# A change to a kernel

A Trainium2 kernel in raw Bass. Each change is traced through the code before it is run; then its result is given, and at the end why.

## The inputs

From the reference program:

~~~python
kernel_name = 'mk_macaron_d1_jaxref_r8_e6e42c'
~~~

The reference program's inputs, by name, type and shape:

~~~text
L0_attn_x: float32 [32, 256, 128]
L0_attn_norm_w: float32 [128]
L0_attn_in_proj_w: float32 [512, 128]
L0_attn_conv_w: float32 [256, 1, 4]
L0_attn_conv_b: float32 [256]
L0_attn_x_proj_w: float32 [160, 256]
L0_attn_dt_proj_w: float32 [256, 128]
L0_attn_dt_proj_b: float32 [256]
L0_attn_A_log: float32 [256, 16]
L0_attn_D_param: float32 [256]
L0_attn_out_proj_w: float32 [128, 256]
L0_ffn_Wg: float32 [128, 8]
L0_ffn_bg: float32 [8]
L0_ffn_W1: float32 [8, 128, 128]
L0_ffn_b1: float32 [8, 128]
L0_ffn_W2: float32 [8, 128, 128]
L0_ffn_b2: float32 [8, 128]
~~~

## The kernel

This version passes the check below. Parts that the changes do not touch are left out, as marked.

~~~python
from contextlib import ExitStack
import concourse.bass as bass
import numpy as np
from concourse import mybir
F32 = mybir.dt.float32
BF16 = mybir.dt.bfloat16
ALU = mybir.AluOpType
ACT = mybir.ActivationFunctionType
AX_X = mybir.AxisListType.X
P = 128
H = 128
L = 256
NTOK = 32 * L
CH = 2 * L
NB = CH // L
J = CH // P
NCH = NTOK // CH
DI = 256
HF = DI // P
N = 16
SLOTS = N
K = 4
R = 128
E = 8
BIG = 1.0e30
XR = 8
HR = 8
LN_EPS, RMS_EPS = 1e-5, 1e-6
FIRST, LAST = -3, NCH + 1
LOOP0, LOOP1 = 3, NCH - 3
G_SEQ = [("oh_f1", 1, 2), ("oh_f2", 0, -2), ("x1", 1, 1), ("x0", 0, 1), ("z0", 0, 1), ("z1", 1, 1),
         ("dtx", 0, 1), ("out", 1, -1), ("y_f1", 0, 2), ("bc", 1, 1), ("dt0", 0, 1), ("dt1", 0, 1),
         ("ln_f1", 1, 3), ("gate_f1", 1, 3), ("y_f2", 0, -2), ("ln_f2", 1, -1), ("gate_f2", 1, -1),
         ("ln_p", 0, 2)]
G_AT = {name: (bank, off) for name, bank, off in G_SEQ}
UNITS = [0, 1, 2, 1, 2, 2, 1, 2, 2, 1, 2, 0, 0, 0, 0, 0]
assert sum(UNITS) == 2 * E
POOL_C = (2, 4, 6, 8, 10, 12, 14)
DR = 12
DECAYS = [0, 1, 2, 3, 8, 9, 10, 11, 4, 5, 6, 7, 12, 13, 14, 15]
DA_AT = [n if n < DR else n - 8 for n in range(N)]
RB = RC = 4
Q = 4
FRONT = {0: 3, 1: -1}
EXPERT = {0: 2, 1: -2}
def g_uses(i, name):
    bank = G_AT[name][0]
    n = sum(0 <= k + off < NCH for k in range(FIRST, i) for _, b, off in G_SEQ if b == bank)
    for other, b, off in G_SEQ:
# ... lines 50 to 52 left out
G_EACH = [sum(b == bank for _, b, _ in G_SEQ) for bank in range(2)]
class Iteration:
    def __init__(self, i0, turn=None):
        self.i0, self.turn = i0, turn
    def value(self, at_i0, each):
        return at_i0 if self.turn is None else at_i0 + 2 * each * self.turn
    def has(self, off):
        return 0 <= self.i0 + off < NCH
    def wait(self, eng, sem, off, each, k):
        n = each * (self.i0 + off) + k
        if n > 0:
            eng.wait_ge(sem, self.value(n, each))
    def wait_full(self, eng, g_full, name):
        bank = G_AT[name][0]
        eng.wait_ge(g_full[bank], self.value(g_uses(self.i0, name) + 1, G_EACH[bank]))
    def wait_read(self, eng, g_free, name):
        bank = G_AT[name][0]
        eng.wait_ge(g_free[bank], self.value(g_uses(self.i0, name) + 1, G_EACH[bank]))
    def wait_free(self, eng, g_free, name):
        bank, n = G_AT[name][0], g_uses(self.i0, name)
        if n > 0:
            eng.wait_ge(g_free[bank], self.value(n, G_EACH[bank]))
    def before(self):
        return Iteration(self.i0 - 1, self.turn)
    def tiles(self, off, j=0, n=J):
        return bass.ds(self.value(J * (self.i0 + off) + j, J) % (J * XR), n)
def schedule(eng, body):
    for i in range(FIRST, LOOP0):
        body(Iteration(i))
    with eng.Fori(0, (LOOP1 - LOOP0) // 2) as turn:
        body(Iteration(LOOP0, turn))
        body(Iteration(LOOP0 + 1, turn))
    for i in range(LOOP0 + (LOOP1 - LOOP0) // 2 * 2, LAST + 1):
        body(Iteration(i))
def on_pool(n):
    return sum(m in POOL_C for m in range(n))
NP, NV = on_pool(N), N - on_pool(N)
def slot_units(s):
    at = sum(UNITS[:s])
    return [(u // E, u % E) for u in range(at, at + UNITS[s])]
def macaron_kernel(nc, x, winT, wxT, wdtT, woT, norm_w, conv_w, conv_b, dt_b, a_log, d_param,
                   wg, bg, w1, b1, w2, b2, ident, rank, diag, block, bc_dram, out):
    with ExitStack() as ctx:
        def sb(name, shape, dt=F32):
            return ctx.enter_context(nc.sbuf_tensor(name, shape, dt))
        def psum(name, shape):
            return ctx.enter_context(nc.psum_tensor(name, shape, F32))
        def sem(name):
            return ctx.enter_context(nc.semaphore(name))
        X = sb("X", [P, XR * J, H])
        Win = sb("Win", [P, 2 * DI])
        Wx = sb("Wx", [P, HF, R])
        Wbc = sb("Wbc", [P, HF, 2 * N])
        Wdt = sb("Wdt", [P, DI])
        Wo = sb("Wo", [P, HF, H])
        Wn = sb("Wn", [P, 1])
        Wc = sb("Wc", [P, HF, K])
        Bc = sb("Bc", [P, HF])
        Bdt = sb("Bdt", [P, HF])
        A = sb("A", [P, HF, N])
        D = sb("D", [P, HF])
        Dd = sb("Dd", [P, HF, P])
        Wg = sb("Wg", [P, E])
# ... lines 116 to 131 left out
        xn = sb("xn", [P, 2, J, H])
        xnT = sb("xnT", [P, 2, CH])
# ... lines 134 to 140 left out
        xrT = yT
        xp = sb("xp", [P, HF, NB, K - 1 + L])
        xs = sb("xs", [P, 2, HF, NB, L])
        zs = sb("zs", [P, 2, HF, CH])
        sp = sb("sp", [P, HF, CH])
        dt = sb("dt", [P, 2, HF, NB, L])
        dtx = sb("dtx", [P, 2, HF, CH])
# ... lines 148 to 152 left out
        bcT = sb("bcT", [2 * N, CH])
        y2 = sb("y2", [P, HF, CH])
# ... lines 155 to 159 left out
        xr = sp[:, 0, :].rearrange("p (j h) -> p j h", j=J)
        xn_p = sp[:, 1, :].rearrange("p (j h) -> p j h", j=J)
        dxs = y2[:, 0, :]
        G = [psum(f"G{b}", [P, CH]) for b in range(2)]
        PH = [psum(f"PH{k}", [P, CH]) for k in range(2)]
        PY = [psum(f"PY{w}", [P, CH]) for w in range(2)]
        Y = psum("Y", [P, HF, CH])
# ... lines 167 to 172 left out
        x_final = sem("x_final")
        x_out = sem("x_out")
        g_full = [sem(f"g{b}_full") for b in range(2)]
        g_free = [sem(f"g{b}_free") for b in range(2)]
# ... lines 177 to 181 left out
        normed = [sem(f"normed_{w}") for w in names]
        rms_normed = sem("rms_normed")
        residual = sem("residual")
# ... lines 185 to 190 left out
        silu_x = sem("silu_x")
        relu = sem("relu")
        soft = sem("soft")
# ... lines 194 to 207 left out
        gated = sem("gated")
# ... lines 209 to 219 left out
        N_ZERO = 7
        N_SET = 9
# ... lines 222 to 274 left out
        def _(pe):
            pe.wait_ge(set_up, N_SET)
            pe.wait_ge(weights_in, 16 * len(loads))
            def transposes(it, name, src):
                b = G_AT[name][0]
                it.wait_free(pe, g_free, name)
                for j in range(J):
                    last = nc.tensor.transpose(G[b][:, P * j:P * (j + 1)], src(j), Id[:, :])
                last.then_inc(g_full[b], 1)
            def product(it, name, rows, terms, wait=True):
                b = G_AT[name][0]
                it.wait_free(pe, g_free, name)
                for k, (lhsT, rhs) in enumerate(terms):
                    last = nc.tensor.matmul(G[b][0:rows, :], lhsT, rhs, start=k == 0, stop=k == len(terms) - 1)
                last.then_inc(g_full[b], 1)
            def first_product(it, w, e):
                off = EXPERT[w]
                if e == 0:
                    it.wait_read(pe, g_free, f"oh_f{w + 1}")
                if e < 2:
                    if it.has(EXPERT[0]) and w == 1:
                        it.wait(pe, gelu[0], EXPERT[0], E, E)
                    elif it.has(EXPERT[1] - 1) and w == 0:
                        it.wait(pe, gelu[1], EXPERT[1] - 1, E, E)
                    else:
                        it.wait(pe, gelu[w], off, E, 0)
                else:
                    it.wait(pe, gelu[w], off, E, e - 1)
                nc.tensor.matmul(PH[e % 2][:, :], Lm[:, e, :], ohT[:, w, :], start=True, stop=False)
                nc.tensor.matmul(PH[e % 2][:, :], W1[:, e, :], xnT[:, w, :], start=False, stop=True) \
                    .then_inc(pre_act[w], 1)
            def second_product(it, w, e):
                off = EXPERT[w]
                it.wait(pe, gelu[w], off, E, e + 1)
                if e == 0:
                    it.wait(pe, y_copied[w], off, 1, 0)
                    nc.tensor.matmul(PY[w][:, :], b_part[:, 1, :], ohT[:, w, :], start=True, stop=False)
                nc.tensor.matmul(PY[w][:, :], W2[:, e, :], hs[:, e % 2, :], start=False, stop=e == E - 1) \
                    .then_inc(w2_done[w], 1)
            def y_transposes(it, w):
                it.wait(pe, y_copied[w], EXPERT[w], 1, 1)
                transposes(it, f"y_f{w + 1}", lambda j: yT[:, P * j:P * (j + 1)])
            def sum_states(it, off, q):
                if q == 0:
                    it.wait(pe, gated, off, 1, 0)
                    for h in range(HF):
                        nc.tensor.matmul(Y[:, h, :], Dd[:, h, :],
                                         xs[:, (it.i0 + off) % 2, h].rearrange("p b l -> p (b l)"),
                                         start=True, stop=False)
                it.wait(pe, added, off, N // Q, q + 1)
                for h in range(HF):
                    last = nc.tensor.matmul(Y[:, h, :], Id[:, :], pair[:, q % 2, h, :],
                                            start=False, stop=q == N // Q - 1)
                last.then_inc(summed, 1)
            def body(it):
                waiting = []
                def next_unit(units):
                    if units:
                        w, e = units.pop(0)
                        if it.has(EXPERT[w]):
                            first_product(it, w, e)
                            waiting.append((w, e))
                            if len(waiting) > 1:
                                second_product(it, *waiting.pop(0))
                    elif waiting and (not slot_units(s) or waiting[0] == (0, E - 1) and not it.has(EXPERT[1])):
                        second_product(it, *waiting.pop(0))
                for s in range(SLOTS):
                    units = slot_units(s)
                    for w in range(2):
                        if s == 0 and it.has(EXPERT[w]):
                            name = f"oh_f{w + 1}"
                            b = G_AT[name][0]
                            it.wait(pe, gate[w], EXPERT[w], 5, 5)
                            it.wait_free(pe, g_free, name)
                            for j in range(J):
                                last = nc.tensor.transpose(Gb[b][0:3 * E, P * j:P * (j + 1)],
                                                           oh[:, w, j].rearrange("p r e -> p (r e)"), Idb[:, :])
                            last.then_inc(g_full[b], 1)
                    c = (it.i0 + 1) % 2
                    xsc = xs[:, c].rearrange("p h b l -> p h (b l)")
                    next_unit(units)
                    if s == 1 and it.has(1):
                        it.before().wait_read(pe, g_free, "ln_p")
                        product(it, "x1", P, [(Win[:, P:2 * P], xrT[:, :])])
                    if s == 3 and it.has(1):
                        product(it, "z0", P, [(Win[:, 2 * P:3 * P], xrT[:, :])])
                    if s == 6 and it.has(1):
                        it.wait(pe, silu_x, 1, 1, 1)
                        product(it, "dtx", P, [(Wx[:, h, :], xsc[:, h, :]) for h in range(HF)])
                    next_unit(units)
                    if s == 2 and it.has(-1):
                        sum_states(it, -1, N // Q - 1)
                    if s % Q == 2 and s > Q and it.has(0):
                        sum_states(it, 0, s // Q - 1)
                    if s == 1 and it.has(1):
                        product(it, "x0", P, [(Win[:, 0:P], xrT[:, :])])
                    if s == 3 and it.has(1):
                        product(it, "z1", P, [(Win[:, 3 * P:4 * P], xrT[:, :])])
                    if s == 6 and it.has(-1):
                        it.wait(pe, gated, -1, 1, 1)
                        it.wait_free(pe, g_free, "out")
                        for j in range(J):
                            for h in range(HF):
                                last = nc.tensor.matmul(G[1][:, P * j:P * (j + 1)], y2[:, h, P * j:P * (j + 1)],
                                                        Wo[:, h, :], start=h == 0, stop=h == HF - 1)
                        last.then_inc(g_full[1], 1)
                    if s == 7 and it.has(2):
                        y_transposes(it, 0)
                    if s == 8 and it.has(1):
                        product(it, "bc", 2 * N, [(Wbc[:, h, :], xsc[:, h, :]) for h in range(HF)])
                    if s in (9, 10) and it.has(1):
                        h = s - 9
                        it.wait_read(pe, g_free, "dtx")
                        product(it, f"dt{h}", P, [(Wdt[:, P * h:P * (h + 1)], dxs[:, :])])
                    if s == 12 and it.has(-2):
                        y_transposes(it, 1)
                    for w in range(2):
                        if s == (10, 13)[w] and it.has(FRONT[w]):
                            it.wait(pe, normed[w], FRONT[w], 1, 1)
                            transposes(it, f"ln_f{w + 1}", lambda j: xn[:, w, j, :])
                        if s == (12, 14)[w] and it.has(FRONT[w]):
                            name = f"gate_f{w + 1}"
                            b = G_AT[name][0]
                            it.wait_read(pe, g_free, f"ln_f{w + 1}")
                            for j in range(J):
                                last = nc.tensor.matmul(G[b][:, E * j:E * (j + 1)], xnT[:, w, P * j:P * (j + 1)],
                                                        Wg[:, :], start=True, stop=True)
                            last.then_inc(g_full[b], 1)
                    if s == 14 and it.has(2):
                        it.wait(pe, rms_normed, 2, 1, 1)
                        transposes(it, "ln_p", lambda j: xr[:, j, :])
            schedule(pe, body)
        @blk.scalar
        def _(act):
            act.wait_ge(weights_in, 16 * len(loads))
            nc.scalar.activation(A[:, :, :], A[:, :, :], ACT.Exp).then_inc(a_exp, 1)
            act.wait_ge(set_up, N_SET)
            act.wait_ge(zeroed, N_ZERO)
            def copy_out(it, name, dst, rows=P):
                b = G_AT[name][0]
                it.wait_full(act, g_full, name)
                nc.scalar.copy(dst, G[b][0:rows, :]).then_inc(g_free[b], 1)
            def y_copy(it, w):
                off = EXPERT[w]
                it.wait(act, w2_done[w], off, E, E)
                if w == 1 and it.has(2):
                    it.wait_full(act, g_full, "y_f1")
                if w == 0 and it.has(-3):
                    it.before().wait_full(act, g_full, "y_f2")
                if w == 1 and not it.has(2) and it.has(-3):
                    it.before().wait_full(act, g_full, "y_f2")
                if w == 0 and not it.has(-3) and it.has(1):
                    it.before().wait_full(act, g_full, "y_f1")
                nc.scalar.copy(yT[:, :], PY[w][:, :]).then_inc(y_copied[w], 1)
            def decays(it, off, states):
                for n in states:
                    last = n - 8 if n >= DR else max(m for m in range(N) if DA_AT[m] == n)
                    it.wait(act, scan, 0, N, last + 1)
                    for h in range(HF):
                        nc.scalar.activation(dA[:, DA_AT[n], h, :, 1:L], dt[:, (it.i0 + off) % 2, h, :, 1:L], ACT.Exp,
                                             scale=A[:, h, n:n + 1]).then_inc(decay, 1)
            def body(it):
                c = (it.i0 + 1) % 2
                for s in range(SLOTS):
                    for w, e in slot_units(s):
                        if it.has(EXPERT[w]):
                            if e >= 2:
                                it.wait(act, w2_done[w], EXPERT[w], E, e - 1)
                            it.wait(act, pre_act[w], EXPERT[w], E, e + 1)
                            nc.scalar.activation(hs[:, e % 2, :], PH[e % 2][:, :], ACT.Gelu).then_inc(gelu[w], 1)
                            if w == 1 and e == 1 and it.has(EXPERT[0]):
                                y_copy(it, 0)
                    if s == 7 and it.has(EXPERT[0]) and not it.has(EXPERT[1]):
                        y_copy(it, 0)
                    if s == 2 and it.has(1):
                        it.wait(act, conv, 1, 2 * (K - 1), 0)
                        for h in (1, 0):
                            it.wait_full(act, g_full, f"x{h}")
                            src = G[h][:, :].rearrange("p (b l) -> p b l", b=NB)
                            nc.scalar.copy(xp[:, h, :, K - 1:K - 1 + L], src)
                            nc.scalar.activation(xs[:, c, h], src, ACT.Identity, scale=Wc[:, h, K - 1:K],
                                                 bias=Bc[:, h:h + 1]).then_inc(g_free[h], 1)
                    if s == 5 and it.has(1):
                        it.wait(act, gated, -1, 1, 1)
                        for h in range(HF):
                            it.wait_full(act, g_full, f"z{h}")
                            nc.scalar.activation(zs[:, c, h, :], G[h][:, :], ACT.Silu).then_inc(g_free[h], 1)
                        it.wait(act, conv, 1, 2 * (K - 1), 2 * (K - 1))
                        nc.scalar.activation(xs[:, c], xs[:, c], ACT.Silu).then_inc(silu_x, 1)
                    if s == 7 and it.has(1):
                        if it.has(-1):
                            it.wait_full(act, g_full, "out")
                        copy_out(it, "dtx", dxs[:, :])
                    if s == 9 and it.has(1):
                        it.wait(act, bc_stored, 1, 16, 0)
                        it.wait_full(act, g_full, "bc")
                        nc.scalar.copy(bcT[:, :], G[1][0:2 * N, :]).then_inc(g_free[1], 1)
                    if s in (9, 10) and it.has(1):
                        h = s - 9
                        if h == 0:
                            it.wait(act, residual, 1, 1, 1)
                        it.wait_full(act, g_full, f"dt{h}")
                        nc.scalar.activation(dt[:, c, h].rearrange("p b l -> p (b l)"), G[0][:, :], ACT.Relu,
                                             bias=Bdt[:, h:h + 1]).then_inc(relu, 1)
                        nc.scalar.activation(sp[:, h, :], G[0][:, :], ACT.Abs, bias=Bdt[:, h:h + 1]) \
                            .then_inc(g_free[0], 1)
                    if s == 11 and it.has(FRONT[0]):
                        copy_out(it, "ln_f1", xnT[:, 0, :])
                    if s == 11 and it.has(EXPERT[1]):
                        y_copy(it, 1)
                    if s == 11 and it.has(0):
                        decays(it, 0, DECAYS[DR:])
                    if s == 12 and it.has(1):
                        it.wait_read(act, g_free, "dt1")
                        nc.scalar.activation(sp[:, :, :], sp[:, :, :], ACT.Exp, scale=-1.0).then_inc(soft, 1)
                        it.wait(act, soft, 1, 2, 1)
                        nc.scalar.activation(sp[:, :, :], sp[:, :, :], ACT.Ln, bias=1.0).then_inc(soft, 1)
                    if s == 13 and it.has(FRONT[1]):
                        copy_out(it, "ln_f2", xnT[:, 1, :])
                    if s == 13 and it.has(1):
                        it.wait(act, dt_ready, 1, 1, 1)
                    if it.has(1) and s >= 13:
                        decays(it, 1, DECAYS[:DR][4 * (s - 13):4 * (s - 12)])
                    if s == 14 and it.has(2):
                        it.wait_full(act, g_full, "ln_p")
                        nc.scalar.copy(xrT[:, :], G[0][:, :]).then_inc(g_free[0], 1)
            schedule(act, body)
        @blk.vector
        def _(dve):
# ... lines 504 to 512 left out
            nc.vector.tensor_scalar(A[:, :, :], A[:, :, :], -1.0, None, ALU.mult).then_inc(set_up, 1)
            nc.vector.tensor_scalar(Win[:, :], Win[:, :], Wn[:, 0:1], None, ALU.mult).then_inc(set_up, 1)
            nc.vector.tensor_copy(b_part[:, :, :], b_raw[:, :, :]).then_inc(set_up, 1)
            for h in range(HF):
                last = nc.vector.tensor_scalar(Dd[:, h, :], Id[:, :], D[:, h:h + 1], None, ALU.mult)
            last.then_inc(set_up, 1)
            dve.wait_ge(set_up, 4)
            nc.vector.tensor_tensor(b_rest[0:2 * E], b_raw[0:2 * E], b_part[0:2 * E], ALU.subtract).then_inc(set_up, 1)
# ... lines 521 to 531 left out
            def norm_stats(it, w, off):
                if w == 0:
                    dve.wait_ge(set_up, N_SET)
                    it.wait(dve, x_in, off, 16, 16)
                for j in range(J):
                    last = nc.vector.bn_stats(stat[:, w, j, :], X[:, it.tiles(off, j, 1), :])
                last.then_inc(stats[w], 1)
                it.wait(dve, stats[w], off, 1, 1)
                it.wait(dve, scale_ready[w], off, 1, 0)
                nc.vector.tensor_copy(ticket[:, 1:2], ticket[:, 0:1])
                for j in range(J):
                    last = nc.vector.bn_aggr(mv[:, w, j, :], stat[:, w, j, :])
                last.then_inc(moments[w], 1)
            def normalize(it, w, off, dst, scale, done):
                for j in range(J):
                    last = nc.vector.tensor_scalar(dst[:, j:j + 1, :], X[:, it.tiles(off, j, 1), :],
                                                   mv[:, w, j, 0:1], scale[:, j:j + 1], ALU.subtract, ALU.mult)
                last.then_inc(done, 1)
            def state_bx(it, off, n):
                c = (it.i0 + off) % 2
                if n == 0:
                    it.wait(dve, dtx_ready, off, 1, 1)
                it.wait(dve, b_in[n % RB], off, 16 * (N // RB), 16 * (n // RB + 1))
                it.wait(dve, paired, off, N // 2, (n - HR) // 2 + 1)
                nc.vector.tensor_tensor(hb[:, n % HR], dtx[:, c], bs[:, n % RB, None, :].broadcast_to([P, HF, CH]),
                                        ALU.mult).then_inc(bx, 1)
# ... lines 558 to 570 left out
            def convolve(it, k):
                c = (it.i0 + 1) % 2
                for h in (1, 0):
                    if k == 0:
                        it.wait_read(dve, g_free, f"x{h}")
                    else:
                        it.wait(dve, conv, 1, 2 * (K - 1), 2 * k - h)
                    nc.vector.scalar_tensor_tensor(xs[:, c, h], xp[:, h, :, k:k + L], Wc[:, h, k:k + 1],
                                                   xs[:, c, h], ALU.mult, ALU.add).then_inc(conv, 1)
            def one_hot(it, w):
                off, name = FRONT[w], f"gate_f{w + 1}"
                b = G_AT[name][0]
                it.wait_full(dve, g_full, name)
                nc.vector.tensor_tensor(lg[:, w].rearrange("p j e -> p (j e)"), G[b][:, 0:J * E], Bg[:, :],
                                        ALU.add).then_inc(g_free[b], 1)
                it.wait_read(dve, g_free, name)
                nc.vector.tensor_reduce(mx[:, w, 0], lg[:, w], AX_X, ALU.max).then_inc(gate[w], 1)
                it.wait(dve, gate[w], off, 5, 1)
                nc.vector.tensor_tensor(eq[:, w], lg[:, w], mx[:, w, 0, :, None].broadcast_to([P, J, E]),
                                        ALU.is_ge).then_inc(gate[w], 1)
                it.wait(dve, gate[w], off, 5, 2)
                nc.vector.tensor_tensor(eq[:, w], eq[:, w], Rank[:, :].rearrange("p (j e) -> p j e", j=J),
                                        ALU.mult).then_inc(gate[w], 1)
                it.wait(dve, gate[w], off, 5, 3)
                nc.vector.tensor_reduce(mx[:, w, 1], eq[:, w], AX_X, ALU.max).then_inc(gate[w], 1)
                it.wait(dve, gate[w], off, 5, 4)
                nc.vector.tensor_tensor(oh[:, w], eq[:, w, :, None, :].broadcast_to([P, J, 3, E]),
                                        mx[:, w, 1, :, None, None].broadcast_to([P, J, 3, E]),
                                        ALU.is_equal).then_inc(gate[w], 1)
            def one_hot_out(it, w):
                name = f"oh_f{w + 1}"
                b = G_AT[name][0]
                it.wait_full(dve, g_full, name)
                nc.vector.tensor_copy(ohT[:, w, :], Gb[b][0:3 * E, 0:CH]).then_inc(g_free[b], 1)
            def add_to_x(it, name, off, scale):
                b = G_AT[name][0]
                it.wait_full(dve, g_full, name)
                xc = X[:, it.tiles(off), :]
                nc.vector.scalar_tensor_tensor(xc, G[b][:, :].rearrange("p (j h) -> p j h", j=J), scale, xc,
                                               ALU.mult, ALU.add).then_inc(g_free[b], 1)
            def body(it):
                for s in range(SLOTS):
                    if it.has(0):
                        state_scan(it, s)
                        if s < N - 1:
                            state_bx(it, 0, s + 1)
                        state_prod(it, s)
                    for w in range(2):
                        if s == 0 and it.has(EXPERT[w]):
                            one_hot_out(it, w)
                    if s == 3 and it.has(-1):
                        it.wait(dve, summed, -1, N // Q, N // Q)
                        nc.vector.tensor_tensor(y2[:, :, :], Y[:, :, :], zs[:, (it.i0 - 1) % 2], ALU.mult) \
                            .then_inc(gated, 1)
                    if s in (3, 4) and it.has(1):
                        for k in {3: (0,), 4: (1, 2)}[s]:
                            convolve(it, k)
                    if s == 5 and it.has(3):
                        norm_stats(it, 0, 3)
                    if s == 7 and it.has(3):
                        it.wait(dve, scale_ready[0], 3, 1, 1)
                        normalize(it, 0, 3, xn[:, 0], rstd[:, 0], normed[0])
                    if s == 7 and it.has(-1):
                        it.wait(dve, residual, -1, 1, 1)
                        add_to_x(it, "out", -1, 1.0)
                    if s == 8 and it.has(2):
                        add_to_x(it, "y_f1", 2, 0.5)
                    if s == 9 and it.has(-1):
                        dve.wait_ge(set_up, N_SET)
                        it.wait_read(dve, g_free, "out")
                        norm_stats(it, 1, -1)
                    if s == 11 and it.has(2):
                        dve.wait_ge(set_up, N_SET)
                        it.wait_read(dve, g_free, "y_f1")
                        norm_stats(it, 2, 2)
                    if s == 11 and it.has(-1):
                        it.wait(dve, scale_ready[1], -1, 1, 1)
                        normalize(it, 1, -1, xn[:, 1], rstd[:, 1], normed[1])
                    if s == 13 and it.has(-2):
                        add_to_x(it, "y_f2", -2, 0.5)
                    if s == 14 and it.has(-2):
                        it.wait_read(dve, g_free, "y_f2")
                        dve.sem_inc(x_final, 1)
                    if s == 13 and it.has(FRONT[0]):
                        one_hot(it, 0)
                    if s == 13 and it.has(2):
                        it.wait(dve, scale_ready[2], 2, 1, 1)
                        it.wait(dve, dt_ready, 1, 1, 1)
                        normalize(it, 2, 2, xr, rms[:, 1], rms_normed)
                        normalize(it, 2, 2, xn_p, rstd[:, 2], normed[2])
                    if s == N - 1:
                        if it.has(FRONT[1]):
                            one_hot(it, 1)
                        if it.has(1):
                            state_bx(it, 1, 0)
            schedule(dve, body)
        @blk.gpsimd
        def _(pool):
            pool.wait_ge(zeroed, N_ZERO)
            def inverse_root(it, w, off):
                m = 5 if w == 2 else 1
                it.wait(pool, moments[w], off, 1, 1)
                nc.gpsimd.tensor_tensor(vt[:, w, :], mv[:, w, :, 1], eps[:, 0], ALU.add).then_inc(pool_ln[w], 1)
                it.wait(pool, pool_ln[w], off, m, 1)
                it.wait(pool, normed[w], off, 1, 0)
                last = nc.gpsimd.tensor_tensor(rstd[:, w, :], vt[:, w, :], half[:, 0:J], ALU.pow)
                if w < 2:
                    last.then_inc(scale_ready[w], 1)
                    return
                last.then_inc(pool_ln[w], 1)
                it.wait(pool, pool_ln[w], off, m, 2)
                nc.gpsimd.tensor_tensor(vt[:, w, :], rstd[:, w, :], rstd[:, w, :], ALU.mult).then_inc(pool_ln[w], 1)
                it.wait(pool, pool_ln[w], off, m, 3)
                nc.gpsimd.tensor_tensor(vt[:, w, :], vt[:, w, :], mv[:, w, :, 1], ALU.mult).then_inc(pool_ln[w], 1)
                it.wait(pool, pool_ln[w], off, m, 4)
                nc.gpsimd.tensor_tensor(vt[:, w, :], vt[:, w, :], eps[:, 1], ALU.add).then_inc(pool_ln[w], 1)
                it.wait(pool, pool_ln[w], off, m, 5)
                nc.gpsimd.tensor_tensor(rms[:, 0], vt[:, w, :], half[:, 0:J], ALU.pow).then_inc(rms_root, 1)
                it.wait(pool, rms_root, off, 1, 1)
                nc.gpsimd.tensor_tensor(rms[:, 1], rms[:, 0], rstd[:, w, :], ALU.mult).then_inc(scale_ready[w], 1)
            def product_c(it, n):
                it.wait(pool, c_in[n % RC], 0, 16 * (N // RC), 16 * (n // RC + 1))
                it.wait(pool, scan, 0, N, n + 1)
                nc.gpsimd.tensor_tensor(hb[:, n % HR], hb[:, n % HR], cs[:, n % RC, None, :].broadcast_to([P, HF, CH]),
                                        ALU.mult).then_inc(prod_p, 1)
            def add_pair(it, off, q):
                dst = 2 if q % 2 else q // 2 % 2
                it.wait(pool, prod, off, NV, 2 * q + 2 - on_pool(2 * q + 2))
                it.wait(pool, prod_p, off, NP, on_pool(2 * q + 2))
                if q % 2 == 0:
                    it.wait(pool, summed, off, N // Q, q // 2 - 1)
                a = 2 * q % HR
                nc.gpsimd.tensor_tensor(pair[:, dst], hb[:, a], hb[:, a + 1], ALU.add).then_inc(paired, 1)
            def add_four(it, off, q):
                it.wait(pool, paired, off, N // 2, 2 * q + 2)
                nc.gpsimd.tensor_tensor(pair[:, q % 2], pair[:, q % 2], pair[:, 2], ALU.add).then_inc(added, 1)
            def body(it):
                c = (it.i0 + 1) % 2
                for s in range(SLOTS):
                    if s == 0 and it.has(-1):
                        add_pair(it, -1, N // 2 - 1)
                        add_four(it, -1, N // Q - 1)
                    if s == 0 and it.has(1):
                        it.wait(pool, normed[2], 1, 1, 1)
                        xc = X[:, it.tiles(1), :]
                        nc.gpsimd.tensor_tensor(xc, xc, xn_p, ALU.add).then_inc(residual, 1)
                    if s % 2 == 0 and s > 0 and it.has(0):
                        add_pair(it, 0, s // 2 - 1)
                        if s % Q == 0:
                            add_four(it, 0, s // Q - 1)
                    if s in POOL_C and it.has(0):
                        product_c(it, s)
                    if s == 6 and it.has(3):
                        inverse_root(it, 0, 3)
                    if s == 10 and it.has(-1):
                        inverse_root(it, 1, -1)
                    if s == 12 and it.has(2):
                        inverse_root(it, 2, 2)
                    if s == 12 and it.has(1):
                        it.wait(pool, soft, 1, 2, 2)
                        d = dt[:, c].rearrange("p h b l -> p h (b l)")
                        nc.gpsimd.tensor_tensor(d, d, sp[:, :, :], ALU.add).then_inc(dt_ready, 1)
                    if s == 13 and it.has(1):
                        it.wait(pool, dt_ready, 1, 1, 1)
                        it.wait(pool, bx, -1, N, N)
                        nc.gpsimd.tensor_tensor(dtx[:, c], d, xs[:, c].rearrange("p h b l -> p h (b l)"),
                                                ALU.mult).then_inc(dtx_ready, 1)
            rms_root = ctx.enter_context(nc.semaphore("rms_root"))
            schedule(pool, body)
def kernel(**inputs):
# ... lines 741 to 745 left out
    def halves(a):
        return flat(a.reshape(HF, P).T)
    rank = np.tile(np.arange(E, 0, -1, dtype=np.float32), (P, J))
# ... lines 749 to 754 left out
    arrays = {
# ... lines 756 to 762 left out
        "wg": flat(v["L0_ffn_Wg"]), "bg": flat(np.tile(v["L0_ffn_bg"], (P, J))),
# ... lines 764 to 770 left out
    args = [nc.dram_tensor(f"in_{k}", a.shape, mybir.dt.from_np(a.dtype), kind="ExternalInput").ap()
            for k, a in arrays.items()]
    out = nc.dram_tensor("out_0", (NTOK, H), F32, kind="ExternalOutput").ap()
    bc_dram = nc.dram_tensor("bc_rows", (2, 2 * N, CH), F32, kind="Internal").ap()
# ... lines 775 to 778 left out
~~~

## The check

Each version is built for the chip and then run in the instruction-level simulator with its race detector on. The run must end, and the outputs must be finite and agree with the reference within bounds. A version can fail by a data race, a semaphore race, a deadlock, NaN or inf, wrong values, a read of memory that it has not written, or a refusal by the build. The simulator fills memory that was never written with NaN and refuses most reads of bytes that still belong to an earlier tile. The race detector takes semaphore waits and drains, with what follows from them, as order. Queue order serves between TensorE's matmuls and transposes, except in the row-tile case below; on another engine it does not order a compute instruction's write after an earlier compute instruction's read, whatever the distance. It also counts as data races, when nothing orders them, two engines on one PSUM bank and 32-partition quadrant, reads included; two matmuls from different row tiles of one tiling mode into one bank and quadrant; and two Pool instructions in which different Q7 cores both read or both write the same 16 partitions, the cores being counted from each operand's start partition. A wait on an engine's compute instruction covers its earlier compute instructions. Most reads of SBUF or PSUM bytes last written under another tensor's name are refused, padding included.

## Change 1, to the kernel above

~~~diff
--- before.py
+++ after.py
@@ -28,11 +28,21 @@
 LN_EPS, RMS_EPS = 1e-5, 1e-6
 FIRST, LAST = -3, NCH + 1
 LOOP0, LOOP1 = 3, NCH - 3
-G_SEQ = [("oh_f1", 1, 2), ("oh_f2", 0, -2), ("x1", 1, 1), ("x0", 0, 1), ("z0", 0, 1), ("z1", 1, 1),
-         ("dtx", 0, 1), ("out", 1, -1), ("y_f1", 0, 2), ("bc", 1, 1), ("dt0", 0, 1), ("dt1", 0, 1),
-         ("ln_f1", 1, 3), ("gate_f1", 1, 3), ("y_f2", 0, -2), ("ln_f2", 1, -1), ("gate_f2", 1, -1),
-         ("ln_p", 0, 2)]
+STAGES = [("oh_f1", 2, 1, 0, -1), ("oh_f2", -2, 0, 0, -1),
+          ("x1", 1, 1, 1, 0), ("x0", 1, 0, 1, 1), ("z0", 1, 0, 3, 0), ("z1", 1, 1, 3, 1),
+          ("dtx", 1, 0, 6, 0), ("out", -1, 1, 6, 1), ("y_f1", 2, 0, 7, 1), ("bc", 1, 1, 8, 1),
+          ("dt0", 1, 0, 9, 1), ("dt1", 1, 0, 10, 1), ("y_f2", -2, 0, 12, 1),
+          ("ln_f1", 3, 1, 10, 1), ("gate_f1", 3, 1, 12, 1), ("ln_f2", -1, 1, 13, 1), ("gate_f2", -1, 1, 14, 1),
+          ("ln_p", 2, 0, 14, 1)]
+PE_AT = {name: at for name, _, _, *at in STAGES}
+G_SEQ = [(name, bank, off) for name, off, bank, _, _ in sorted(STAGES, key=lambda stage: stage[3:])]
 G_AT = {name: (bank, off) for name, bank, off in G_SEQ}
+ACT_AT = {"taps": 2, "silu": 5, "dtx": 7, "bc": 9, "dt0": 9, "dt1": 10, "ln_f1": 11, "y_f1": 7, "y_f2": 11,
+          "late_decays": 11, "soft": 12, "ln_f2": 13, "decays": 13, "ln_p": 14}
+DVE_AT = {"gated": 3, "tap0": 3, "tap12": 4, "stats_f1": 5, "norm_f1": 7, "out": 7, "y_f1": 8, "stats_f2": 9,
+          "stats_p": 11, "norm_f2": 11, "y_f2": 13, "x_final": 14, "gate_f1": 13, "norm_p": 13, "gate_f2": 15}
+SUMS, LAST_SUM = (6, 10, 14), 2
+POOL_AT = {"residual": 0, "root_f1": 6, "root_f2": 10, "root_p": 12, "dt": 12, "dtx": 13}
 UNITS = [0, 1, 2, 1, 2, 2, 1, 2, 2, 1, 2, 0, 0, 0, 0, 0]
 assert sum(UNITS) == 2 * E
 POOL_C = (2, 4, 6, 8, 10, 12, 14)
@@ -326,6 +336,56 @@
                     last = nc.tensor.matmul(Y[:, h, :], Id[:, :], pair[:, q % 2, h, :],
                                             start=False, stop=q == N // Q - 1)
                 last.then_inc(summed, 1)
+            def stages(it, c, xsc, s, place):
+                def now(name):
+                    return PE_AT[name] == [s, place] and it.has(G_AT[name][1])
+                if now("x1"):
+                    it.before().wait_read(pe, g_free, "ln_p")
+                    product(it, "x1", P, [(Win[:, P:2 * P], xrT[:, :])])
+                if now("x0"):
+                    product(it, "x0", P, [(Win[:, 0:P], xrT[:, :])])
+                if now("z0"):
+                    product(it, "z0", P, [(Win[:, 2 * P:3 * P], xrT[:, :])])
+                if now("z1"):
+                    product(it, "z1", P, [(Win[:, 3 * P:4 * P], xrT[:, :])])
+                if now("dtx"):
+                    it.wait(pe, silu_x, 1, 1, 1)
+                    product(it, "dtx", P, [(Wx[:, h, :], xsc[:, h, :]) for h in range(HF)])
+                if now("out"):
+                    it.wait(pe, gated, -1, 1, 1)
+                    it.wait_free(pe, g_free, "out")
+                    b = G_AT["out"][0]
+                    for j in range(J):
+                        for h in range(HF):
+                            last = nc.tensor.matmul(G[b][:, P * j:P * (j + 1)], y2[:, h, P * j:P * (j + 1)],
+                                                    Wo[:, h, :], start=h == 0, stop=h == HF - 1)
+                    last.then_inc(g_full[b], 1)
+                if now("y_f1"):
+                    y_transposes(it, 0)
+                if now("bc"):
+                    product(it, "bc", 2 * N, [(Wbc[:, h, :], xsc[:, h, :]) for h in range(HF)])
+                for h in range(HF):
+                    if now(f"dt{h}"):
+                        it.wait_read(pe, g_free, "dtx")
+                        product(it, f"dt{h}", P, [(Wdt[:, P * h:P * (h + 1)], dxs[:, :])])
+                if now("y_f2"):
+                    y_transposes(it, 1)
+                for w in range(2):
+                    if now(f"ln_f{w + 1}"):
+                        it.wait(pe, normed[w], FRONT[w], 1, 1)
+                        transposes(it, f"ln_f{w + 1}", lambda j: xn[:, w, j, :])
+                    if now(f"gate_f{w + 1}"):
+                        name = f"gate_f{w + 1}"
+                        b = G_AT[name][0]
+                        it.wait_read(pe, g_free, f"ln_f{w + 1}")
+                        it.wait_free(pe, g_free, name)
+                        for j in range(J):
+                            last = nc.tensor.matmul(G[b][:, E * j:E * (j + 1)], xnT[:, w, P * j:P * (j + 1)],
+                                                    Wg[:, :], start=True, stop=True)
+                        last.then_inc(g_full[b], 1)
+                if now("ln_p"):
+                    it.wait(pe, rms_normed, 2, 1, 1)
+                    transposes(it, "ln_p", lambda j: xr[:, j, :])
             def body(it):
                 waiting = []
                 def next_unit(units):
@@ -353,56 +413,13 @@
                     c = (it.i0 + 1) % 2
                     xsc = xs[:, c].rearrange("p h b l -> p h (b l)")
                     next_unit(units)
-                    if s == 1 and it.has(1):
-                        it.before().wait_read(pe, g_free, "ln_p")
-                        product(it, "x1", P, [(Win[:, P:2 * P], xrT[:, :])])
-                    if s == 3 and it.has(1):
-                        product(it, "z0", P, [(Win[:, 2 * P:3 * P], xrT[:, :])])
-                    if s == 6 and it.has(1):
-                        it.wait(pe, silu_x, 1, 1, 1)
-                        product(it, "dtx", P, [(Wx[:, h, :], xsc[:, h, :]) for h in range(HF)])
+                    stages(it, c, xsc, s, 0)
                     next_unit(units)
-                    if s == 2 and it.has(-1):
+                    if s == LAST_SUM and it.has(-1):
                         sum_states(it, -1, N // Q - 1)
-                    if s % Q == 2 and s > Q and it.has(0):
-                        sum_states(it, 0, s // Q - 1)
-                    if s == 1 and it.has(1):
-                        product(it, "x0", P, [(Win[:, 0:P], xrT[:, :])])
-                    if s == 3 and it.has(1):
-                        product(it, "z1", P, [(Win[:, 3 * P:4 * P], xrT[:, :])])
-                    if s == 6 and it.has(-1):
-                        it.wait(pe, gated, -1, 1, 1)
-                        it.wait_free(pe, g_free, "out")
-                        for j in range(J):
-                            for h in range(HF):
-                                last = nc.tensor.matmul(G[1][:, P * j:P * (j + 1)], y2[:, h, P * j:P * (j + 1)],
-                                                        Wo[:, h, :], start=h == 0, stop=h == HF - 1)
-                        last.then_inc(g_full[1], 1)
-                    if s == 7 and it.has(2):
-                        y_transposes(it, 0)
-                    if s == 8 and it.has(1):
-                        product(it, "bc", 2 * N, [(Wbc[:, h, :], xsc[:, h, :]) for h in range(HF)])
-                    if s in (9, 10) and it.has(1):
-                        h = s - 9
-                        it.wait_read(pe, g_free, "dtx")
-                        product(it, f"dt{h}", P, [(Wdt[:, P * h:P * (h + 1)], dxs[:, :])])
-                    if s == 12 and it.has(-2):
-                        y_transposes(it, 1)
-                    for w in range(2):
-                        if s == (10, 13)[w] and it.has(FRONT[w]):
-                            it.wait(pe, normed[w], FRONT[w], 1, 1)
-                            transposes(it, f"ln_f{w + 1}", lambda j: xn[:, w, j, :])
-                        if s == (12, 14)[w] and it.has(FRONT[w]):
-                            name = f"gate_f{w + 1}"
-                            b = G_AT[name][0]
-                            it.wait_read(pe, g_free, f"ln_f{w + 1}")
-                            for j in range(J):
-                                last = nc.tensor.matmul(G[b][:, E * j:E * (j + 1)], xnT[:, w, P * j:P * (j + 1)],
-                                                        Wg[:, :], start=True, stop=True)
-                            last.then_inc(g_full[b], 1)
-                    if s == 14 and it.has(2):
-                        it.wait(pe, rms_normed, 2, 1, 1)
-                        transposes(it, "ln_p", lambda j: xr[:, j, :])
+                    if s in SUMS and it.has(0):
+                        sum_states(it, 0, SUMS.index(s))
+                    stages(it, c, xsc, s, 1)
             schedule(pe, body)
         @blk.scalar
         def _(act):
@@ -442,62 +459,62 @@
                                 it.wait(act, w2_done[w], EXPERT[w], E, e - 1)
                             it.wait(act, pre_act[w], EXPERT[w], E, e + 1)
                             nc.scalar.activation(hs[:, e % 2, :], PH[e % 2][:, :], ACT.Gelu).then_inc(gelu[w], 1)
-                            if w == 1 and e == 1 and it.has(EXPERT[0]):
-                                y_copy(it, 0)
-                    if s == 7 and it.has(EXPERT[0]) and not it.has(EXPERT[1]):
+                    if s == ACT_AT["y_f1"] and it.has(EXPERT[0]):
                         y_copy(it, 0)
-                    if s == 2 and it.has(1):
+                    if s == ACT_AT["taps"] and it.has(1):
                         it.wait(act, conv, 1, 2 * (K - 1), 0)
                         for h in (1, 0):
+                            b = G_AT[f"x{h}"][0]
                             it.wait_full(act, g_full, f"x{h}")
-                            src = G[h][:, :].rearrange("p (b l) -> p b l", b=NB)
+                            src = G[b][:, :].rearrange("p (b l) -> p b l", b=NB)
                             nc.scalar.copy(xp[:, h, :, K - 1:K - 1 + L], src)
                             nc.scalar.activation(xs[:, c, h], src, ACT.Identity, scale=Wc[:, h, K - 1:K],
-                                                 bias=Bc[:, h:h + 1]).then_inc(g_free[h], 1)
-                    if s == 5 and it.has(1):
+                                                 bias=Bc[:, h:h + 1]).then_inc(g_free[b], 1)
+                    if s == ACT_AT["silu"] and it.has(1):
                         it.wait(act, gated, -1, 1, 1)
                         for h in range(HF):
                             it.wait_full(act, g_full, f"z{h}")
-                            nc.scalar.activation(zs[:, c, h, :], G[h][:, :], ACT.Silu).then_inc(g_free[h], 1)
+                            b = G_AT[f"z{h}"][0]
+                            nc.scalar.activation(zs[:, c, h, :], G[b][:, :], ACT.Silu).then_inc(g_free[b], 1)
                         it.wait(act, conv, 1, 2 * (K - 1), 2 * (K - 1))
                         nc.scalar.activation(xs[:, c], xs[:, c], ACT.Silu).then_inc(silu_x, 1)
-                    if s == 7 and it.has(1):
+                    if s == ACT_AT["dtx"] and it.has(1):
                         if it.has(-1):
                             it.wait_full(act, g_full, "out")
                         copy_out(it, "dtx", dxs[:, :])
-                    if s == 9 and it.has(1):
+                    if s == ACT_AT["bc"] and it.has(1):
                         it.wait(act, bc_stored, 1, 16, 0)
-                        it.wait_full(act, g_full, "bc")
-                        nc.scalar.copy(bcT[:, :], G[1][0:2 * N, :]).then_inc(g_free[1], 1)
-                    if s in (9, 10) and it.has(1):
-                        h = s - 9
-                        if h == 0:
-                            it.wait(act, residual, 1, 1, 1)
+                        copy_out(it, "bc", bcT[:, :], 2 * N)
+                    for h in range(HF):
+                        if s != ACT_AT[f"dt{h}"] or not it.has(1):
+                            continue
+                        it.wait(act, residual, 1, 1, 1)
+                        b = G_AT[f"dt{h}"][0]
                         it.wait_full(act, g_full, f"dt{h}")
-                        nc.scalar.activation(dt[:, c, h].rearrange("p b l -> p (b l)"), G[0][:, :], ACT.Relu,
+                        nc.scalar.activation(dt[:, c, h].rearrange("p b l -> p (b l)"), G[b][:, :], ACT.Relu,
                                              bias=Bdt[:, h:h + 1]).then_inc(relu, 1)
-                        nc.scalar.activation(sp[:, h, :], G[0][:, :], ACT.Abs, bias=Bdt[:, h:h + 1]) \
-                            .then_inc(g_free[0], 1)
-                    if s == 11 and it.has(FRONT[0]):
+                        nc.scalar.activation(sp[:, h, :], G[b][:, :], ACT.Abs, bias=Bdt[:, h:h + 1]) \
+                            .then_inc(g_free[b], 1)
+                    if s == ACT_AT["ln_f1"] and it.has(FRONT[0]):
                         copy_out(it, "ln_f1", xnT[:, 0, :])
-                    if s == 11 and it.has(EXPERT[1]):
+                    if s == ACT_AT["y_f2"] and it.has(EXPERT[1]):
                         y_copy(it, 1)
-                    if s == 11 and it.has(0):
+                    if s == ACT_AT["late_decays"] and it.has(0):
                         decays(it, 0, DECAYS[DR:])
-                    if s == 12 and it.has(1):
+                    if s == ACT_AT["soft"] and it.has(1):
                         it.wait_read(act, g_free, "dt1")
                         nc.scalar.activation(sp[:, :, :], sp[:, :, :], ACT.Exp, scale=-1.0).then_inc(soft, 1)
                         it.wait(act, soft, 1, 2, 1)
                         nc.scalar.activation(sp[:, :, :], sp[:, :, :], ACT.Ln, bias=1.0).then_inc(soft, 1)
-                    if s == 13 and it.has(FRONT[1]):
+                    if s == ACT_AT["ln_f2"] and it.has(FRONT[1]):
                         copy_out(it, "ln_f2", xnT[:, 1, :])
-                    if s == 13 and it.has(1):
+                    k = s - ACT_AT["decays"]
+                    if it.has(1) and k == 0:
                         it.wait(act, dt_ready, 1, 1, 1)
-                    if it.has(1) and s >= 13:
-                        decays(it, 1, DECAYS[:DR][4 * (s - 13):4 * (s - 12)])
-                    if s == 14 and it.has(2):
-                        it.wait_full(act, g_full, "ln_p")
-                        nc.scalar.copy(xrT[:, :], G[0][:, :]).then_inc(g_free[0], 1)
+                    if it.has(1) and 0 <= k < 3:
+                        decays(it, 1, DECAYS[:DR][4 * k:4 * (k + 1)])
+                    if s == ACT_AT["ln_p"] and it.has(2):
+                        copy_out(it, "ln_p", xrT[:, :])
             schedule(act, body)
         @blk.vector
         def _(dve):
@@ -618,51 +635,52 @@
                     for w in range(2):
                         if s == 0 and it.has(EXPERT[w]):
                             one_hot_out(it, w)
-                    if s == 3 and it.has(-1):
+                    if s == DVE_AT["gated"] and it.has(-1):
                         it.wait(dve, summed, -1, N // Q, N // Q)
                         nc.vector.tensor_tensor(y2[:, :, :], Y[:, :, :], zs[:, (it.i0 - 1) % 2], ALU.mult) \
                             .then_inc(gated, 1)
-                    if s in (3, 4) and it.has(1):
-                        for k in {3: (0,), 4: (1, 2)}[s]:
-                            convolve(it, k)
-                    if s == 5 and it.has(3):
+                    if s == DVE_AT["tap0"] and it.has(1):
+                        convolve(it, 0)
+                    if s == DVE_AT["tap12"] and it.has(1):
+                        convolve(it, 1)
+                        convolve(it, 2)
+                    if s == DVE_AT["stats_f1"] and it.has(3):
                         norm_stats(it, 0, 3)
-                    if s == 7 and it.has(3):
+                    if s == DVE_AT["norm_f1"] and it.has(3):
                         it.wait(dve, scale_ready[0], 3, 1, 1)
                         normalize(it, 0, 3, xn[:, 0], rstd[:, 0], normed[0])
-                    if s == 7 and it.has(-1):
+                    if s == DVE_AT["out"] and it.has(-1):
                         it.wait(dve, residual, -1, 1, 1)
                         add_to_x(it, "out", -1, 1.0)
-                    if s == 8 and it.has(2):
+                    if s == DVE_AT["y_f1"] and it.has(2):
                         add_to_x(it, "y_f1", 2, 0.5)
-                    if s == 9 and it.has(-1):
+                    if s == DVE_AT["stats_f2"] and it.has(-1):
                         dve.wait_ge(set_up, N_SET)
                         it.wait_read(dve, g_free, "out")
                         norm_stats(it, 1, -1)
-                    if s == 11 and it.has(2):
+                    if s == DVE_AT["stats_p"] and it.has(2):
                         dve.wait_ge(set_up, N_SET)
                         it.wait_read(dve, g_free, "y_f1")
                         norm_stats(it, 2, 2)
-                    if s == 11 and it.has(-1):
+                    if s == DVE_AT["norm_f2"] and it.has(-1):
                         it.wait(dve, scale_ready[1], -1, 1, 1)
                         normalize(it, 1, -1, xn[:, 1], rstd[:, 1], normed[1])
-                    if s == 13 and it.has(-2):
+                    if s == DVE_AT["y_f2"] and it.has(-2):
                         add_to_x(it, "y_f2", -2, 0.5)
-                    if s == 14 and it.has(-2):
+                    if s == DVE_AT["x_final"] and it.has(-2):
                         it.wait_read(dve, g_free, "y_f2")
                         dve.sem_inc(x_final, 1)
-                    if s == 13 and it.has(FRONT[0]):
+                    if s == DVE_AT["gate_f1"] and it.has(FRONT[0]):
                         one_hot(it, 0)
-                    if s == 13 and it.has(2):
+                    if s == DVE_AT["norm_p"] and it.has(2):
                         it.wait(dve, scale_ready[2], 2, 1, 1)
                         it.wait(dve, dt_ready, 1, 1, 1)
                         normalize(it, 2, 2, xr, rms[:, 1], rms_normed)
                         normalize(it, 2, 2, xn_p, rstd[:, 2], normed[2])
-                    if s == N - 1:
-                        if it.has(FRONT[1]):
-                            one_hot(it, 1)
-                        if it.has(1):
-                            state_bx(it, 1, 0)
+                    if s == DVE_AT["gate_f2"] and it.has(FRONT[1]):
+                        one_hot(it, 1)
+                    if s == N - 1 and it.has(1):
+                        state_bx(it, 1, 0)
             schedule(dve, body)
         @blk.gpsimd
         def _(pool):
@@ -710,7 +728,7 @@
                     if s == 0 and it.has(-1):
                         add_pair(it, -1, N // 2 - 1)
                         add_four(it, -1, N // Q - 1)
-                    if s == 0 and it.has(1):
+                    if s == POOL_AT["residual"] and it.has(1):
                         it.wait(pool, normed[2], 1, 1, 1)
                         xc = X[:, it.tiles(1), :]
                         nc.gpsimd.tensor_tensor(xc, xc, xn_p, ALU.add).then_inc(residual, 1)
@@ -720,17 +738,17 @@
                             add_four(it, 0, s // Q - 1)
                     if s in POOL_C and it.has(0):
                         product_c(it, s)
-                    if s == 6 and it.has(3):
+                    if s == POOL_AT["root_f1"] and it.has(3):
                         inverse_root(it, 0, 3)
-                    if s == 10 and it.has(-1):
+                    if s == POOL_AT["root_f2"] and it.has(-1):
                         inverse_root(it, 1, -1)
-                    if s == 12 and it.has(2):
+                    if s == POOL_AT["root_p"] and it.has(2):
                         inverse_root(it, 2, 2)
-                    if s == 12 and it.has(1):
+                    if s == POOL_AT["dt"] and it.has(1):
                         it.wait(pool, soft, 1, 2, 2)
                         d = dt[:, c].rearrange("p h b l -> p h (b l)")
                         nc.gpsimd.tensor_tensor(d, d, sp[:, :, :], ALU.add).then_inc(dt_ready, 1)
-                    if s == 13 and it.has(1):
+                    if s == POOL_AT["dtx"] and it.has(1):
                         it.wait(pool, dt_ready, 1, 1, 1)
                         it.wait(pool, bx, -1, N, N)
                         nc.gpsimd.tensor_tensor(dtx[:, c], d, xs[:, c].rearrange("p h b l -> p h (b l)"),
~~~

### Trace

Step 1, the diff in order.
- Constants: `STAGES` replaces the literal `G_SEQ`, which is now sorted from it. `PE_AT`, `ACT_AT`, `DVE_AT`, `SUMS`, `LAST_SUM` and `POOL_AT` hold slot numbers.
- PE: a new `stages(it, c, xsc, s, place)` holds the products and transposes on G[0], G[1], with `g_full`/`g_free`. The gate product gains a `wait_free`.
- PE body: the inline blocks give way to `stages(..., 0)` and `stages(..., 1)`, with sums from `LAST_SUM` and `SUMS`.
- ACT: `y_copy(it, 0)` leaves the unit loop for slot 7 (PY[0], yT, `y_copied[0]`). Banks come from `G_AT`, `residual` is waited on for both dt halves, and `bc` and `ln_p` go through `copy_out`.
- DVE and Pool: slot literals become table lookups. No new tensor, shape or semaphore.

Step 2, `G_SEQ`. Does the sorted list keep each bank's order and the (name, bank, off) shape? The tuples are (name, off, bank, slot, place), and the comprehension emits `(name, bank, off)`, as `g_uses` unpacks them. The key `stage[3:]` is (slot, place), and the sort is stable. Result: oh_f1, oh_f2, x1, x0, z0, z1, dtx, out, y_f1, bc, dt0, dt1, ln_f1, y_f2, gate_f1, ln_f2, gate_f2, ln_p. Bank 0: oh_f2, x0, z0, dtx, y_f1, dt0, dt1, y_f2, ln_p. Bank 1: oh_f1, x1, z1, out, bc, ln_f1, gate_f1, ln_f2, gate_f2. The old list gives the same two sequences; only y_f2 against gate_f1 swapped, and they sit in different banks. Offsets also agree (out -1, y_f1 2, ln_f1 3, ln_f2 -1, ln_p 2). Two lines of `g_uses` are left out, but the printed count filters by `b == bank`. Counts per bank stay 9 and 9.

Step 3, PE issue order. `*at` makes a list, and `PE_AT[name] == [s, place]` compares list with list, so it can match. Place -1 is never asked of `stages`; the oh transposes stay inline. By slot:
- slot 1: x1 at place 0, x0 at place 1. Slot 3: z0, z1.
- slot 6: dtx at place 0, then `next_unit`, then `sum_states(it, 0, 0)`, then out.
- slots 7, 8 and 9: y_f1, bc and dt0.
- slot 10: sum 1, dt1, then ln_f1 (the dt loop precedes the w loop).
- slot 12: y_f2 then gate_f1. Slot 13: ln_f2. Slot 14: sum 2, gate_f2, ln_p.

The removed code had sums at s % 4 == 2, s > 4, which is 6, 10, 14 with index s // 4 - 1 = 0, 1, 2; `SUMS.index(s)` gives the same. `LAST_SUM` is 2. The instruction sequence on PE is unchanged, and it matches `G_SEQ` in each bank.

Step 4, waits in the moved blocks. x1 keeps `it.before().wait_read(pe, g_free, "ln_p")`; dtx keeps `silu_x`; out keeps `gated` and `wait_free`; dt keeps the read of dtx; ln_f keeps `normed`; ln_p keeps `rms_normed`. Could the added gate `wait_free` block? Its n is the count of bank uses before the gate. The use just before gate_f1 is ln_f1 of the same iteration and offset, so n equals `g_uses(ln_f1) + 1`, the value the line above already waits for. The same holds for ln_f2 and gate_f2. It adds no new edge. The lambda over `w` is called inside `transposes` at once, so late binding does not bite.

Step 5, the one true reorder: `y_copy(it, 0)`. `UNITS` sums give slot 1: u0; slot 2: u1, u2; slot 3: u3; slot 4: u4, u5; slot 5: u6, u7; slot 6: u8; slot 7: u9, u10. So slot 7 holds (1,1) and (1,2). Before: Gelu(1,1), y_copy 0, Gelu(1,2). Now: Gelu(1,1), Gelu(1,2), y_copy 0. Can Gelu(1,2) wait for something behind y_copy 0?

It waits for `w2_done[1]` at e - 1 = 1 and `pre_act[1]` at 3 within the iteration. On PE, slot 6 issues first(1,0) and second(0,7). In slot 7 the first `next_unit` issues first(1,1), second(1,0); the second issues first(1,2), second(1,1). Only then does `stages(..., 1)` issue `y_transposes(it, 0)`, the PE wait for `y_copied[0]`. first(1,2) waits for `gelu[1]` 1, second(1,0) for `gelu[1]` 1, second(1,1) for `gelu[1]` 2: units (1,0) and (1,1), both ahead of Gelu(1,2) on ACT. The b_part product before second(1,0) waits for `y_copied[1]` of the previous chunk, made in the previous iteration's slot 11. No cycle.

Step 6, the same reorder at the edges. NCH is 16: unrolled i = -3..2, the loop covers 3..12, tail 13..17.
- i = -2: has(2), not has(-2). The old code took the separate branch at slot 7; the new line runs at the same place. In slot 6 units [(1,0)] is popped with no product, then the `elif` drains (0,7), so `w2_done[0]` reaches E before y_f1.
- i = 2: both experts run; step 5 applies. Middle trip i = 6: the same.
- i = 13: has(2) is 15, still valid; both run. i = 14 to 17: no expert 0, and neither version makes y_copy 0. In all, 16 copies for chunks 0..15.

Step 7, does the later y_copy 0 break a data order? It writes `yT`, which is also `xrT`. Readers x1, x0, z0, z1 are PE slots 1 to 3, before second(0,7) whose `w2_done[0]` E is awaited; that covers earlier PE instructions. The previous y_f2 read is awaited by `it.before().wait_full(act, g_full, "y_f2")`. The next writer, y_copy 1 at slot 11, awaits y_f1. PY[0]'s next writer awaits `y_copied[0]` in `second_product`. Does anyone use `gelu[1]` 3 as proof that y_copy 0 is done? y_f1 transposes and the PY[0] restart use `y_copied[0]` itself. For Gelu(1,2), hs[0] and PH[0] keep `w2_done[1]` and `pre_act[1]`, and first(1,4) keeps `gelu[1]` 3 before rewriting PH[0]. Closed.

Step 8, the rest of ACT. For x and z, bank equals h in the table, so G and `g_free` indices hold. `copy_out(it, "bc", bcT[:, :], 2 * N)` reads `G[1][0:32, :]` as before, with `bc_stored` still ahead. dt uses bank 0; the second `residual` wait repeats a value already reached. `continue` skips only the h loop. Decays: k = s - 13 yields slices 0:4, 4:8, 8:12, and `dt_ready` is awaited at k = 0. ln_p stays behind the decays of slot 14.

Step 9, DVE and Pool. Slot 3: gated, tap 0; slot 4: taps 1, 2; slot 7: norm_f1, out; slot 11: stats_p, norm_f2; slot 13: y_f2, gate_f1, norm_p; slot 15: gate_f2, then `state_bx(it, 1, 0)`. All as before. Pool's six numbers (0, 6, 10, 12, 12, 13) repeat the old literals, and `d` is still set in slot 12 before slot 13 uses it. The left-out `state_scan`, `state_prod` and `store_x` are not touched.

Step 10, G bank collisions. The Trainium skill's PSUM page makes any two engines on one bank and quadrant an error; each product still opens with `wait_free` on its bank and each reader with `wait_full`. The `g_free` increments of ACT and DVE keep their order, since neither engine's sequence of G readers changed.

Step 11, weighing. No fault was met. The riskiest new access is y_copy 0's write of yT after Gelu(1,2); it is closed by `it.wait(act, w2_done[w], off, E, E)` for the order, and by PE issuing first(1,2) ahead of `y_transposes` against deadlock. The forecast is that the version passes.

Verdict before the run: it passes the check (chance of passing: 95 in 100).

### Result

The version passed the check.

## Why change 1 passed

A near version deadlocked:

~~~text
DeadlockException: Deadlock detected!
simulate(): machine quiescent with 7 timeline(s) still parked — deadlock:
  Core 0: ACT waits for PE, PE waits for ACT.
  The program has branches, so an instruction said to be still to come may never run.
  Core 0: ACT is stuck at I-2916 (Activation, kernel.py:461): pre_act_f2 (Sem131) is 3 and must be >= 4. PE I-1399 (Matmult, kernel.py:314) would add 1, but comes 6 instructions after I-1392, where PE is stuck; 60 more instructions would add to it.
[cut]
~~~

From that version to this one:

~~~diff
--- before.py
+++ after.py
@@ -38,5 +38,5 @@
 G_SEQ = [(name, bank, off) for name, off, bank, _, _ in sorted(STAGES, key=lambda stage: stage[3:])]
 G_AT = {name: (bank, off) for name, bank, off in G_SEQ}
-ACT_AT = {"taps": 2, "silu": 5, "dtx": 7, "bc": 9, "dt0": 9, "dt1": 10, "ln_f1": 11, "y_f1": 8, "y_f2": 11,
+ACT_AT = {"taps": 2, "silu": 5, "dtx": 7, "bc": 9, "dt0": 9, "dt1": 10, "ln_f1": 11, "y_f1": 7, "y_f2": 11,
           "late_decays": 11, "soft": 12, "ln_f2": 13, "decays": 13, "ln_p": 14}
 DVE_AT = {"gated": 3, "tap0": 3, "tap12": 4, "stats_f1": 5, "norm_f1": 7, "out": 7, "y_f1": 8, "stats_f2": 9,
~~~

The place most open to breaking is `y_copy(it, 0)`, which the change moves behind both Gelus of slot 7. It used to run inside the unit loop, straight after Gelu(1,1); now `if s == ACT_AT["y_f1"] and it.has(EXPERT[0]):` runs it after Gelu(1,2). The reversed order is harmless because `"y_f1": 7` keeps it ahead of slot 8.

On PE, slot 7 issues both of its units, (1,1) and (1,2), and only then, in `stages(it, c, xsc, s, 1)`, `y_transposes(it, 0)`, which waits for `y_copied[0]`. So everything Gelu(1,2) needs, `pre_act[1]` at 3 and `w2_done[1]` at 1, is issued ahead of that wait.

The near version differs only in `"y_f1": 8`. Slot 8 holds units (1,3) and (1,4), so on ACT Gelu(1,3) comes ahead of the copy. It needs the fourth increment of `pre_act[1]`, from first(1,3), which PE issues in slot 8, behind the slot 7 wait for the copy. The message shows this: `pre_act_f2` is 3 and must be >= 4, with "ACT waits for PE, PE waits for ACT". It cuts PE's own wait, which is likely the one on `y_copied[0]`, at i = 2, the first iteration with both experts. The rule is from the message, which counts I-1399 as coming after the instruction where PE is stuck: an engine's queue stops at an unmet wait.

On a chip. No chip run of this version is shown, and a pass in the simulator leaves that open.

The trace in hindsight. Step 5 decided it: it laid out slot 7's units on both engines and found first(1,2) and second(1,0) issued before `y_transposes(it, 0)`. The near version's run confirms that one slot later the same chain closes into a cycle. Step 10's "each product still opens with `wait_free`" is false for the gate products: before the change they waited only for the read of `ln_f1` or `ln_f2`, and the `wait_free` is new there, as step 4 says. It is redundant, so the finding stands. Step 2 rested partly on `g_uses` and says that two lines of it are left out; the marker there leaves out three, lines 50 to 52. The pass settles that the resulting counts work. The other recounts, 9 uses per bank, 16 chunks and the unit slots, agree with the code.

To carry over. When a fixed position in a slot loop becomes a table entry, compare it with the other engine's issue order: a copy that PE waits for in one slot must not come, on its own queue, behind work that needs a product PE issues only after that wait.
